# A change to a kernel

A Trainium2 kernel in raw Bass. Each change is traced through the code before it is run; then its result is given, and at the end why.

## The inputs

From the reference program:

~~~python
kernel_name = 'mk_xattn_ffn_d2_seqx_r4_8ca3ec'
~~~

The reference program's inputs, by name, type and shape:

~~~text
x: float32 [64, 128, 256]
ctx_1024: float32 [64, 128, 256]
L0_xattn_Wq: float32 [256, 256]
L0_xattn_bq: float32 [256]
L0_xattn_Wk: float32 [256, 256]
L0_xattn_bk: float32 [256]
L0_xattn_Wv: float32 [256, 256]
L0_xattn_bv: float32 [256]
L0_xattn_Wo: float32 [256, 256]
L0_xattn_bo: float32 [256]
L0_ffn_ln1_w: float32 [256]
L0_ffn_ln1_b: float32 [256]
L0_ffn_ln2_w: float32 [256]
L0_ffn_ln2_b: float32 [256]
L0_ffn_smha_sim: float32 [256, 8]
L0_ffn_smha_gates: float32 [8]
L0_ffn_q_proj: float32 [8, 256, 128]
L0_ffn_k_proj: float32 [8, 256, 128]
L0_ffn_v_proj: float32 [8, 256, 128]
L0_ffn_o_proj: float32 [8, 128, 256]
L0_ffn_moe_sim: float32 [256, 8]
L0_ffn_moe_gates: float32 [8]
L0_ffn_w1: float32 [8, 256, 256]
L0_ffn_w2: float32 [8, 256, 256]
L1_xattn_Wq: float32 [256, 256]
L1_xattn_bq: float32 [256]
L1_xattn_Wk: float32 [256, 256]
L1_xattn_bk: float32 [256]
L1_xattn_Wv: float32 [256, 256]
L1_xattn_bv: float32 [256]
L1_xattn_Wo: float32 [256, 256]
L1_xattn_bo: float32 [256]
L1_ffn_router_w: float32 [8, 256]
L1_ffn_router_b: float32 [8]
L1_ffn_expert_w: float32 [8, 256, 256]
L1_ffn_expert_b: float32 [8, 256]
~~~

## The kernel

This version passes the check below. Parts that the changes do not touch are left out, as marked.

~~~python
from collections import namedtuple
from contextlib import ExitStack
import numpy as np
import concourse.bass as bass
from concourse import mybir
F32 = mybir.dt.float32
F32R = mybir.dt.float32r
BF16 = mybir.dt.bfloat16
U32 = mybir.dt.uint32
I32 = mybir.dt.int32
ALU = mybir.AluOpType
ACT = mybir.ActivationFunctionType
AX = mybir.AxisListType
P = 128
C = 256
KT = C // P
H = 16
D = C // H
E = 8
HID = 128
# ... lines 21 to 26 left out
N_SEQ = 64
# ... lines 28 to 32 left out
def wait(eng, sem, value):
    if isinstance(value, int) and value <= 0:
        return
    eng.wait_ge(sem, value)
def is_(index, value):
    return isinstance(index, int) and index == value
def mm3(pe, out, left, right, first, last):
    pe.matmul(out, left[0], right[0], start=first, stop=False)
    pe.matmul(out, left[1], right[0], start=False, stop=False)
    return pe.matmul(out, left[0], right[1], start=False, stop=last)
def clear(nc, sems):
    with nc.Block() as block:
        @block.sync
        def _(sp):
            for sem in sems:
                sp.sem_clear(sem)
def constants():
# ... lines 50 to 58 left out
        for _ in range(3):
# ... lines 60 to 74 left out
    return {
# ... lines 76 to 83 left out
        "region": np.tile(np.arange(E) * (N_SEQ * P + P), (P, 1)),
        "token": np.arange(N_SEQ)[None, :] * P + k[:, None],
        "tiles": np.tile(np.arange(N_SEQ + E), (P, 1)),
        "rank": np.tile(np.arange(E, 0, -1), (P, 2, 1)),
# ... lines 88 to 95 left out
def layouts(a):
    on_partitions = lambda w: w.reshape(KT, P, -1).transpose(1, 0, 2).reshape(P, -1)
    def score_order(w):
        return w.reshape(-1, UNITS, 2, 2, D).transpose(0, 2, 1, 3, 4).reshape(w.shape)
    def value_order(w):
        return w.reshape(-1, 2, 2, UH, D).transpose(0, 2, 1, 3, 4).reshape(w.shape)
    def output_order(w):
        return w.reshape(KT, 2, UH, D, C).transpose(0, 2, 1, 3, 4).reshape(C, C)
    def attention_weights(wq, wk, wv, wo):
        return np.concatenate([on_partitions(w) for w in (score_order(wq), score_order(wk), value_order(wv),
                                                          output_order(wo))], 1)
    a = dict(a)
    for L in ("L0", "L1"):
        for n in ("bq", "bk"):
            a[f"{L}_xattn_{n}"] = score_order(a[f"{L}_xattn_{n}"])
        a[f"{L}_xattn_bv"] = value_order(a[f"{L}_xattn_bv"])
    n_seq = a["ctx_1024"].shape[0]
    ctx = a["ctx_1024"].reshape(n_seq // 2, 2, P, KT, P).transpose(0, 4, 3, 1, 2).reshape(n_seq // 2, P, KT * 2 * P)
# ... lines 114 to 120 stand in the diff
        "rows": np.concatenate([a[n] for n, _ in ROWS]),
        "columns": np.concatenate([on_partitions(columns[n]) for n, _ in COLUMNS], 1),
        "expert_b": expert_b,
        "weights0": attention_weights(*(w.T for w in L0)),
        "weights1": np.concatenate([on_partitions(w) for w in qkv] + [w for w in a["L0_ffn_o_proj"]], 1),
        "weights2": np.concatenate([on_partitions(w) for n in ("w1", "w2") for w in a[f"L0_ffn_{n}"]], 1),
        "weights3": attention_weights(*L1),
        "weights4": np.concatenate([on_partitions(w.T) for w in a["L1_ffn_expert_w"]], 1),
    }
def prepare(nc, S, name, pieces=(), norms=0, starts=()):
    hi_done = S.sem(f"{name}_hi")
    lo_done = S.sem(f"{name}_lo")
    step = S.sem(f"{name}_step")
    root = S.sem(f"{name}_root")
# ... lines 135 to 138 left out
    def rests(eng, some, by_pool):
        for n, (hi, lo, src) in some:
            if (n % 4 == 1 and n + 1 < len(pieces)) == by_pool:
                eng.wait_ge(hi_done, n + 1)
                eng.tensor_tensor(lo, src, hi.bitcast(F32), ALU.subtract).then_inc(lo_done, 1)
    with nc.Block() as block:
# ... lines 145 to 150 left out
        def _(act):
            def rounds(some):
                for _, (hi, _, src) in some:
                    act.activation(hi, src, ACT.Copy).then_inc(hi_done, 1)
# ... lines 155 to 198 left out
def attention_pieces(S, W):
    raw = S.raw[:, 0:4 * KT * C].rearrange("p (w k c) -> p w k c", w=4, k=KT)
    return [(W.hi[:, w], W.lo[:, w], raw[:, w]) for w in range(4)]
def attention(nc, S, L, ctx_dram, W, bias, counted, load_next):
    NP = S.n_seq // 2
    UP = 2 * UNITS
    with ExitStack() as mem:
        def sb(name, shape, dt=F32):
            return mem.enter_context(nc.sbuf_tensor(f"{L}_{name}", shape, dt))
        own_sems = []
        def sem(name):
            own_sems.append(mem.enter_context(nc.semaphore(f"{L}_{name}")))
            return own_sems[-1]
# ... lines 212 to 232 left out
        y_ps = S.bank[7].rearrange("p (s c) -> p s c", s=2)
        ctx_loaded = [sem("ctx_even_loaded"), sem("ctx_odd_loaded")]
        n_ready, bo_added, x_done = sem("n_ready"), sem("bo_added"), sem("x_done")
        tn_ready, nhi_ready, nlo_ready = sem("tn_ready"), sem("nhi_ready"), sem("nlo_ready")
        chi_ready, clo_ready = sem("chi_ready"), sem("clo_ready")
        q_made, k_made, v_made, y_made = sem("q_made"), sem("k_made"), sem("v_made"), sem("y_made")
        q_ready, kT_ready, v_ready, v_cleared = sem("q_ready"), sem("kT_ready"), sem("v_ready"), sem("v_cleared")
        halves_ready = sem("halves_ready")
        scores_ready, max_ready, exp_done = sem("scores_ready"), sem("max_ready"), sem("exp_done")
        pT_made, pT_ready, pv_done, o_kept = sem("pT_made"), sem("pT_ready"), sem("pv_done"), sem("o_kept")
        recip_done, recip_spread, recip_turned = sem("recip_done"), sem("recip_spread"), sem("recip_turned")
        o_done, o_ready, stats_done = sem("o_done"), sem("o_ready"), sem("stats_done")
# ... lines 245 to 254 left out
        with nc.Block() as block:
# ... lines 256 to 272 left out
            def _(pe):
                def turn_n(p):
                    wait(pe, n_ready, p + 1)
# ... lines 276 to 280 left out
                    last.then_inc(tn_ready, 1)
                def project_k(p, b):
                    pe.wait_ge(clo_ready, p + 1)
                    pe.wait_ge(nlo_ready, p + 1)
# ... lines 285 to 296 left out
                def project_q(p, m):
                    if m == 0:
                        pe.wait_ge(nlo_ready, p + 1)
# ... lines 300 to 304 left out
                def project_o(p, s):
# ... lines 306 to 314 left out
                    last.then_inc(y_made, 1)
                def score(p, b, s):
                    wait(pe, exp_done, UP * p + UNITS * s)
# ... lines 318 to 338 left out
                def turn_p(p, k):
                    wait(pe, exp_done, UP * p + k + 1)
# ... lines 341 to 403 left out
            def _(act):
                def round_n(p):
                    act.wait_ge(tn_ready, p + 1)
                    wait(act, q_made, 2 * p)
                    act.activation(nT[0][:], nT_ps, ACT.Copy).then_inc(nhi_ready, 1)
# ... lines 409 to 419 left out
                def exps(p, k):
# ... lines 421 to 425 left out
                    for i in range(UH):
                        last = act.activation(probs[:, k % 2, i, :], score_bank[u][:, i, :], ACT.Exp,
                                              bias=neg_max[:, u, i:i + 1], scale=-1.0,
                                              accum_out=sums[:, s, u // 2, i, u % 2:u % 2 + 1])
                    last.then_inc(exp_done, 1)
# ... lines 431 to 460 left out
            def _(dve):
                def norm(p):
                    wait(dve, tn_ready, p)
# ... lines 464 to 467 left out
                    last.then_inc(n_ready, 1)
                def rest_n(p):
                    dve.wait_ge(nhi_ready, p + 1)
                    dve.tensor_tensor(nT[1][:], nT_ps, nT[0][:].bitcast(F32), ALU.subtract).then_inc(nlo_ready, 1)
# ... lines 472 to 558 left out
            def _(pool):
                def rest_c(p, b):
                    pool.wait_ge(chi_ready, p + 1)
                    hi, lo = (t[:, b].rearrange("p k t -> p (k t)") for t in cT)
# ... lines 563 to 577 left out
                def normalize(p, s):
# ... lines 579 to 582 left out
                    hi, lo = (t[:, s].rearrange("p k t -> p (k t)") for t in oT)
# ... lines 584 to 604 left out
def gate_weights(nc, S, name, G, starts, chunks):
    step, squares, root = (S.sem(f"{name}_{n}") for n in ("step", "squares", "root"))
    with nc.sbuf_tensor(f"{name}_ones", [P, P], F32) as ones, nc.Block() as block:
# ... lines 608 to 612 left out
        def _(dve):
# ... lines 614 to 629 left out
            hi, lo = G.split[:, :, 0:E], G.split[:, :, E:2 * E]
# ... lines 631 to 646 left out
def gate_tiles(sb, n):
    one = {f: sb(f"gate_{f}", [P, n]) for f in ("square_sum", "squared", "rnorm", "peak", "none", "total")}
# ... lines 649 to 654 left out
        last = pe.matmul(out[:, 0:E], left[1][k], columns[:, k, 0:E], start=False, stop=k == KT - 1)
# ... lines 656 to 668 left out
        last = stt(T.partial[:, i, :], dots[:, i, E:2 * E], T.rnorm[:, i:i + 1], G.gates[:], ALU.mult, ALU.subtract)
    then(last)
    for i in each:
        last = stt(T.logit[:, i, :], dots[:, i, 0:E], T.rnorm[:, i:i + 1], T.partial[:, i, :], ALU.mult, ALU.add)
# ... lines 673 to 675 left out
        last = dve.max(T.best[:, i, :], T.logit[:, i, :])
# ... lines 677 to 687 left out
        last = dve.max(T.order[:, i, :], T.key[:, i, :])
# ... lines 689 to 694 left out
        last = ts(T.active[:, i, :], T.key[:, i, :], T.order[:, i, 1:2], T.none[:, i:i + 1], ALU.is_ge, ALU.mult)
# ... lines 696 to 702 left out
        last = ts(out[:, i, :], T.exp[:, i, :], T.total[:, i:i + 1], None, ALU.mult)
# ... lines 704 to 713 left out
def mixture_attention(nc, S, L, W, G, ln_w, ln_b, hs_dram, load_next):
    NS = S.n_seq
    Q3 = 3 * HID
    with ExitStack() as mem:
        def sb(name, shape, dt=F32):
            return mem.enter_context(nc.sbuf_tensor(f"{L}_{name}", shape, dt))
        own_sems = []
        def sem(name):
            own_sems.append(mem.enter_context(nc.semaphore(f"{L}_{name}")))
            return own_sems[-1]
# ... lines 724 to 753 left out
        M = named(**{n: sem(n) for n in names})
        hs_stored = [sem("hs_even_stored"), sem("hs_odd_stored")]
        has = lambda s, ahead: not any(is_(s, NS - 1 - d) for d in range(ahead))
        with nc.Block() as block:
# ... lines 758 to 769 left out
            def _(pe):
# ... lines 771 to 819 left out
                def step(s, b):
                    first, one, two = is_(s, 0), has(s, 1), has(s, 2)
# ... lines 822 to 849 left out
            def _(act):
# ... lines 851 to 902 left out
                def step(s, b):
                    first, one, two = is_(s, 0), has(s, 1), has(s, 2)
# ... lines 905 to 935 left out
            def _(dve):
# ... lines 937 to 992 left out
                def first_ln(s):
                    wait(dve, M.o_even_added, 4 * (s - 1) + 1)
                    dve.tensor_scalar(y[:], S.x[:, s, :], S.mean[:, bass.ds(s, 1)], S.rstd[:, bass.ds(s, 1)],
                                      ALU.subtract, ALU.mult).then_inc(M.y_ready, 1)
                def weigh_out(s, b, n):
                    dve.wait_ge(M.o_even_made, 2 * s + n // 2 + 1)
                    for i in range(2):
                        at = 4 * s + n + i
                        if n == 0 and i == 0:
                            dve.wait_ge(M.y_ready, s + 1)
# ... lines 1003 to 1005 left out
                        dve.scalar_tensor_tensor(hs_even[:], o_bank[0][:, i, :], rw_out[:, b, 2 * n + i:2 * n + i + 1],
                                                 (hs_even if n or i else y)[:], ALU.mult, ALU.add).then_inc(M.o_even_added, 1)
# ... lines 1008 to 1017 left out
                def step(s, b):
                    first, one, two, three = is_(s, 0), has(s, 1), has(s, 2), has(s, 3)
# ... lines 1020 to 1066 left out
            def _(pool):
                def root(s):
                    pool.wait_ge(M.guarded, s + 1)
                    wait(pool, M.gate_step, GATE_STEPS * (s - 1) + 2)
                    pool.tensor_tensor(T.rnorm[:], T.squared[:], S.minus_half[:, 0:T.n], ALU.pow).then_inc(M.rooted, 1)
                def affine(s, b):
                    pool.wait_ge(M.n_made, s + 1)
                    pool.tensor_tensor(normed[:, b, :], normed[:, b, :], ln_w[:], ALU.mult).then_inc(M.scaled, 1)
                    pool.wait_ge(M.scaled, s + 1)
                    pool.tensor_tensor(normed[:, b, :], normed[:, b, :], ln_b[:], ALU.add).then_inc(M.n_ready, 1)
# ... lines 1077 to 1088 left out
                def step(s, b):
                    first, one, two, three = is_(s, 0), has(s, 1), has(s, 2), has(s, 3)
# ... lines 1091 to 1119 left out
def mixture_mlp(nc, S, L, W, G, ln_w, ln_b, hs_dram, load_next):
    NS = S.n_seq
    NP = NS // 2
    with ExitStack() as mem:
        def sb(name, shape, dt=F32):
            return mem.enter_context(nc.sbuf_tensor(f"{L}_{name}", shape, dt))
        own_sems = []
        def sem(name):
            own_sems.append(mem.enter_context(nc.semaphore(f"{L}_{name}")))
            return own_sems[-1]
# ... lines 1130 to 1145 left out
        M = named(**{n: sem(n) for n in names})
        hs_loaded = [sem("hs_even_loaded"), sem("hs_odd_loaded")]
        has = lambda p, ahead: not any(is_(p, NP - 1 - d) for d in range(ahead))
        with nc.Block() as block:
# ... lines 1150 to 1161 left out
            def _(pe):
                def turn_n(p):
                    pe.wait_ge(M.n_ready, p + 1)
                    wait(pe, M.nlo_ready, p)
# ... lines 1166 to 1168 left out
                    last.then_inc(M.tn_ready, 1)
                def dot_gate(p, b):
                    pe.wait_ge(M.nlo_ready, p + 1)
                    wait(pe, M.gate_step, GATE_STEPS * (p - 1) + 2)
# ... lines 1173 to 1175 left out
                    last.then_inc(M.dots_made, 1)
                def up(p, b, e):
                    wait(pe, M.ihi_ready, E * p + e - 1)
                    if e == 0:
                        pe.wait_ge(M.nlo_ready, p + 1)
# ... lines 1181 to 1211 left out
            def _(act):
                def round_n(p, b):
                    act.wait_ge(M.tn_ready, p + 1)
                    wait(act, M.up_made, E * (p - 1))
                    act.activation(nT[0][:, b], nT_ps, ACT.Copy).then_inc(M.nhi_ready, 1)
                def squares(p):
                    act.wait_ge(M.n_ready, p + 1)
# ... lines 1219 to 1241 left out
            def _(dve):
                def norm(p, b):
                    dve.wait_ge(hs_loaded[b], 8 * (p - b) + 16)
                    wait(dve, M.tn_ready, p)
# ... lines 1246 to 1251 left out
                def rest_n(p, b):
                    dve.wait_ge(M.nhi_ready, p + 1)
                    dve.tensor_tensor(nT[1][:, b], nT_ps, nT[0][:, b].bitcast(F32), ALU.subtract).then_inc(M.nlo_ready, 1)
# ... lines 1255 to 1258 left out
                def gate_first(p):
                    dve.wait_ge(M.dots_made, p + 1)
# ... lines 1261 to 1270 left out
                def add(p, b, e):
# ... lines 1272 to 1277 left out
                    for s in range(2):
                        dve.scalar_tensor_tensor(total[:, b, s, :], out[:, s, :], rw[:, b, s, e:e + 1],
                                                 total[:, b, s, :] if e else S.x[:, 2 * p + s, :],
                                                 ALU.mult, ALU.add).then_inc(M.added, 1)
# ... lines 1282 to 1319 left out
            def _(pool):
                def root(p):
                    pool.wait_ge(M.guarded, p + 1)
                    wait(pool, M.gate_step, GATE_STEPS * (p - 1) + 2)
                    pool.tensor_tensor(T.rnorm[:], T.squared[:], S.minus_half[:, 0:T.n], ALU.pow).then_inc(M.rooted, 1)
                def gate_exp(p):
                    pool.wait_ge(M.gate_step, GATE_STEPS * p + GATE_BEFORE)
                    pool.tensor_tensor(T.exp[:], S.euler[:], T.shifted[:], ALU.pow).then_inc(M.gate_exp, 1)
                def affine(p):
                    pool.wait_ge(M.n_made, p + 1)
                    wide = lambda t: t[:].unsqueeze(1).broadcast_to([P, 2, C])
                    pool.tensor_tensor(normed[:], normed[:], wide(ln_w), ALU.mult).then_inc(M.scaled, 1)
                    pool.wait_ge(M.scaled, p + 1)
                    pool.tensor_tensor(normed[:], normed[:], wide(ln_b), ALU.add).then_inc(M.n_ready, 1)
                def step(p, b):
                    if has(p, 1):
                        root(p + 1)
                        gate_exp(p + 1)
                    if has(p, 2):
                        affine(p + 2)
                affine(0)
                root(0)
                gate_exp(0)
# ... lines 1343 to 1356 stand in the diff
        def sb(name, shape, dt=F32):
            return mem.enter_context(nc.sbuf_tensor(f"{L}_{name}", shape, dt))
        own_sems = []
        def sem(name):
            own_sems.append(mem.enter_context(nc.semaphore(f"{L}_{name}")))
            return own_sems[-1]
        normed = sb("normed", [P, 2, 2, C])
        nT = [sb("nT_hi", [P, 2, KT, 2 * P], F32R), sb("nT_lo", [P, 2, KT, 2 * P], F32R)]
        partial, logit, tied, exp, place = (sb(n, [P, GS, E]) for n in ("partial", "logit", "tied", "exp", "place"))
        chosen = sb("chosen", [P, NG, GS, E], BF16)
# ... lines 1367 to 1369 left out
        mine = sb("mine", [P, NG, E])
        so_far, so_far16 = sb("so_far", [P, NG, E]), sb("so_far16", [P, NG, E], BF16)
        ones16 = sb("ones16", [P, P], BF16)
        fill = sb("fill", [P, ROW])
        count, many = sb("count", [1, E]), sb("many", [1, E, TOKENS // P])
        sums = sb("sums", [1, 4, 2 * E])
        passed, passed_tiles = sb("passed", [1, TILES, E]), sb("passed_tiles", [1, TILES, E])
# ... lines 1377 to 1394 stand in the diff
        loaded = [sem(f"tile{b}_loaded") for b in range(NB)]
        sent = [sem(f"tile{b}_sent") for b in range(NB)]
# ... lines 1397 to 1402 stand in the diff
                sp.wait_ge(M.table_ready, 1)
                for e in range(E):
                    at = sp.value_load(fill_at[0:1, e:e + 1], min_val=0, max_val=E * REGION)
                    sp.dma_start(sorted_rows[bass.ds(at, P), :], fill[:]).then_inc(M.filled, 16)
                sp.wait_ge(M.scattered, 16 * S.n_seq)
                sp.wait_ge(M.filled, 16 * 2 * E)
                for t in range(TILES):
                    b = t % NB
                    at = sp.value_load(row_at[0:1, t:t + 1], min_val=0, max_val=E * REGION + (E - 1) * P)
                    wait(sp, sent[b], 16 * (t // NB))
                    sp.dma_start(tile[:, b, :], sorted_rows[bass.ds(at, P), :]).then_inc(loaded[b], 16)
                for b in range(NB):
                    sp.wait_ge(sent[b], 16 * ((TILES - 1 - b) // NB + 1))
            @block.tensor
            def _(pe):
                def turn_n(p):
                    pe.wait_ge(M.n_ready, 2 * p + 2)
                    wait(pe, M.nlo_ready, p - 1)
                    for k in range(KT):
                        for s in range(2):
                            last = pe.transpose(nT_ps[p % 2][:, k, s * P:(s + 1) * P], normed[:, p % 2, s, k * P:(k + 1) * P],
                                                S.ident[:])
                    last.then_inc(M.tn_ready, 1)
                def dot_router(p):
                    g = p // GROUP
                    pe.wait_ge(M.nlo_ready, p + 1)
                    wait(pe, M.dots_read, 2 * (g - 1))
# ... lines 1430 to 1432 left out
                    last.then_inc(M.dots_made, 1)
                def places(g):
# ... lines 1435 to 1437 left out
                    pe.matmul(flat(place_ps[g % 2]), S.before16, flat(chosen[:, g]), start=True, stop=True)
                    for s in range(GS - 1):
                        rest = GS - 1 - s
                        last = pe.matmul(place_ps[g % 2][:, s + 1:, :], ones16[:],
                                         chosen[:, g, s, :].unsqueeze(1).broadcast_to([P, rest, E]),
                                         start=False, stop=True, skip_group_check=True)
                    if g:
                        pe.wait_ge(M.so_far_ready, g)
                        last = pe.matmul(place_ps[g % 2], ones16[:],
                                         so_far16[:, g - 1, :].unsqueeze(1).broadcast_to([P, GS, E]),
                                         start=False, stop=True, skip_group_check=True)
                    last.then_inc(M.place_made, 1)
                turn_n(0)
                for p in range(NP):
# ... lines 1452 to 1486 stand in the diff
                def norm(p):
                    wait(act, M.tn_ready, p - 1)
                    for s in range(2):
                        n = 2 * p + s
                        act.activation(normed[:, p % 2, s, :], S.x[:, n, :], ACT.Identity, bias=S.rows[:, n, C:C + 1],
                                       scale=S.rstd[:, n:n + 1]).then_inc(M.n_ready, 1)
                def round_n(p):
# ... lines 1494 to 1524 stand in the diff
                tt = dve.tensor_tensor
                def rest_n(p):
                    dve.wait_ge(M.nhi_ready, p + 1)
                    tt(nT[1][:, p % 2], nT_ps[p % 2], nT[0][:, p % 2].bitcast(F32), ALU.subtract).then_inc(M.nlo_ready, 1)
                wide = lambda t: t[:].unsqueeze(2).broadcast_to([P, GS, E])
                over = lambda t: t.unsqueeze(1).broadcast_to([P, GS, E])
                def chain(signal, done):
# ... lines 1532 to 1537 left out
                def choose(g):
                    then = chain(M.gate_step, 6 * g)
                    dve.wait_ge(M.dots_made, GROUP * (g + 1))
                    tt(partial[:], dots_ps[g % 2][:, :, E:2 * E], over(R.bias[:]), ALU.add).then_inc(M.dots_read, 1)
                    dve.wait_ge(M.dots_read, 2 * g + 1)
                    tt(logit[:], dots_ps[g % 2][:, :, 0:E], partial[:], ALU.add).then_inc(M.dots_read, 1)
                    dve.wait_ge(M.dots_read, 2 * g + 2)
                    then(dve.tensor_reduce(top[:], logit[:], AX.X, ALU.max))
                    then(tt(tied[:], logit[:], wide(top), ALU.is_ge))
                    then(tt(tied[:], tied[:], over(S.rank[:, 0, :]), ALU.mult))
                    tt(logit[:], logit[:], wide(top), ALU.subtract).then_inc(M.logits_ready, 1)
                    then(dve.tensor_reduce(order[:], tied[:], AX.X, ALU.max))
                    tt(chosen[:, g], over(S.rank[:, 0, :]), wide(order), ALU.is_equal).then_inc(M.chosen_ready, 1)
                    dve.wait_ge(M.chosen_ready, g + 1)
                    then(dve.tensor_reduce(mine[:, g, :], chosen[:, g].rearrange("p s e -> p e s"), AX.X, ALU.add))
                    if g:
                        then(tt(so_far[:, g, :], so_far[:, g - 1, :], mine[:, g, :], ALU.add))
                    else:
                        then(dve.tensor_copy(so_far[:, g, :], mine[:, g, :]))
                    dve.tensor_copy(so_far16[:, g, :], so_far[:, g, :]).then_inc(M.so_far_ready, 1)
                def weigh(g):
                    then = chain(M.weighed, 3 * g)
                    dve.wait_ge(M.exp_done, g + 1)
# ... lines 1561 to 1570 left out
                def table():
# ... lines 1572 to 1587 left out
                    then(tt(begun[:], S.tiles[0:1, :], begun[:], ALU.subtract))
                    then(dve.tensor_scalar(row[:], expert[:], float(REGION), None, ALU.mult))
                    then(dve.scalar_tensor_tensor(row[:], begun[:], float(P), row[:], ALU.mult, ALU.add))
                    then(dve.tensor_copy(row_at[:], row[:]))
                    then(dve.tensor_scalar(expert[:], expert[:], float(E - 1), None, ALU.min))
                    then(dve.tensor_copy(expert_at[:], expert[:]))
                    then(tt(fill_row[:], count[:], S.region[0:1, :], ALU.add))
                    dve.tensor_copy(fill_at[:], fill_row[:]).then_inc(M.table_ready, 1)
                dve.memset(sums[:], 0.0).then_inc(M.set, 1)
                dve.memset(fill[:], 0.0).then_inc(M.set, 1)
                dve.wait_ge(M.set, 2)
                dve.memset(fill[:, ROW - 1:ROW].bitcast(U32), 1 << 20).then_inc(M.set, 1)
                dve.memset(ones16[:], 1.0)
# ... lines 1601 to 1631 stand in the diff
                    if t:
                        combine(t - 1)
                combine(TILES - 1)
            @block.gpsimd
            def _(pool):
                pool.wait_ge(M.meta, 3)
                for s in range(S.n_seq):
                    if s % GS == 0:
                        pool.wait_ge(M.slots_ready, s // GS + 1)
                        pool.wait_ge(M.weighed, 3 * (s // GS + 1))
                    pool.indirect_dma_start(sorted_rows, bass.IndirectOffsetOnAxis(slots[:, s:s + 1], 0),
                                            S.rows[:, s, :], None).then_inc(M.scattered, 16)
                for t in range(TILES):
                    b = t % NB
                    pool.wait_ge(M.y_ready, t + 1)
                    pool.indirect_dma_start(out_rows, bass.IndirectOffsetOnAxis(tile[:, b, ROW - 1:ROW].bitcast(U32), 0),
                                            tile[:, b, 0:C], None, bounds_check=TOKENS - 1, oob_is_err=False
                                            ).then_inc(sent[b], 16)
        clear(nc, own_sems)
def load_x(dma, S, a, n):
    at = slice(n * CHUNK, (n + 1) * CHUNK)
    dma.dma_start(S.x[:, at, :], a["x"][at].rearrange("s t c -> t s c")).then_inc(S.x_loaded[n], 16)
def x_stats(dve, S, n):
    dve.wait_ge(S.x_loaded[n], 16)
    for s in range(n * CHUNK, (n + 1) * CHUNK):
        last = dve.bn_stats(S.stats[:, s, :], S.x[:, s, :])
    last.then_inc(S.x_measured, 1)
def setup(nc, S, a):
    loaded, weights = S.sem("setup_loaded"), S.sem("weights0_loaded")
    S.x_loaded = [S.sem(f"x{n}_loaded") for n in range(S.n_seq // CHUNK)]
    S.x_measured = S.sem("x_measured")
    with nc.Block() as block:
        @block.sync
        def _(sp):
            sp.dma_start(S.columns[:], a["columns"]).then_inc(loaded, 16)
            sp.dma_start(S.row_tile[:], a["rows"].partition_broadcast(P)).then_inc(loaded, 16)
            sp.dma_start(S.constants[:], a["constants"]).then_inc(loaded, 16)
            sp.dma_start(S.raw[:, 0:4 * KT * C], a["weights0"]).then_inc(weights, 16)
# ... lines 1670 to 1686 left out
def program(nc, a, out, phases=5):
    with ExitStack() as mem:
        def sb(name, shape, dt=F32):
            return mem.enter_context(nc.sbuf_tensor(name, shape, dt))
        S = Named()
        S.n_seq = a["x"].shape[0]
        S.sem = lambda name: mem.enter_context(nc.semaphore(name))
        S.bank = [mem.enter_context(nc.psum_tensor(f"bank{n}", [P, 512], F32))[:] for n in range(8)]
        S.rows = sb("x_all", [P, S.n_seq, ROW])
        S.x = S.rows[:, :, 0:C]
        S.stats = sb("stats", [P, S.n_seq, 6])
        S.mean, S.var, S.root = (sb(n, [P, S.n_seq]) for n in ("mean", "var", "root"))
        S.rstd, S.rstd2 = sb("rstd", [P, S.n_seq]), sb("rstd2", [P, S.n_seq])
        S.raw = sb("raw_weights", [P, 2 * E * KT * C])
        S.carrier = sb("carrier", [P, 2])
# ... lines 1702 to 1706 left out
        S.constants = sb("constants", [P, sum(widths)])
        c = dict(zip(shapes, parts(S.constants, widths)))
        S.ident, S.hidden, S.head_half, S.minus_half = c["ident"], c["hidden"], c["head_half"], c["minus_half"]
        S.hide_q16, S.hide_k16, S.count_q16, S.count_k16, S.before16 = (
            c[n].bitcast(BF16) for n in ("hide_q", "hide_k", "count_q", "count_k", "before"))
        S.region, S.token, S.tiles = c["region"], c["token"], c["tiles"]
        S.rank, S.euler = (c[n].rearrange("p (s e) -> p s e", e=E) for n in ("rank", "euler"))
        S.row_tile = sb("rows", [P, sum(w for _, w in ROWS)])
        row = dict(zip([n for n, _ in ROWS], parts(S.row_tile, [w for _, w in ROWS])))
        S.columns = sb("columns", [P, KT * sum(w for _, w in COLUMNS)])
        column = dict(zip([n for n, _ in COLUMNS], parts(S.columns, [KT * w for _, w in COLUMNS])))
        by_expert = lambda name: column[name].rearrange("p (k e) -> p k e", k=KT)
        def gate(name):
            return named(sim=by_expert(f"{name}_sim"), work=sb(f"{name}_work", [P, KT, E]), norm=sb(f"{name}_norm", [P, E]),
                         split=sb(f"{name}_split", [P, KT, 2 * E], F32R)[:], gates=row[f"{name}_gates"])
# ... lines 1722 to 1725 left out
        R = named(raw=by_expert("L1_ffn_router_w"), split=sb("router_split", [P, KT, 2 * E], F32R)[:],
                  bias=row["L1_ffn_router_b"])
        hs_dram = nc.dram_tensor("hs", a["x"].shape, F32).ap()
        def weights(own, name, shape):
            return [own.enter_context(nc.sbuf_tensor(f"{name}_{part}", shape, F32R)) for part in ("hi", "lo")]
        weights_loaded = [S.sem(f"weights{n}_loaded") for n in range(1, 5)]
        def load_weights(n):
            def start(dma):
                source = a[f"weights{n}"]
                dma.dma_start(S.raw[:, 0:source.shape[1]], source).then_inc(weights_loaded[n - 1], 16)
# ... lines 1736 to 1738 left out
        with ExitStack() as own:
            W = Named()
# ... lines 1741 to 1749 left out
        if phases >= 2:
            with ExitStack() as own:
                W = Named()
                W.hi, W.lo = weights(own, "W1", [P, E, KT, 3 * HID])
                W.o_hi, W.o_lo = weights(own, "W1_o", [P, E, C])
                raw = S.raw[:, 0:E * KT * 3 * HID].rearrange("p (e k w) -> p e k w", e=E, k=KT)
# ... lines 1756 to 1758 left out
                mixture_attention(nc, S, "M1", W, attention_gate, *ln1, hs_dram, load_weights(2))
        if phases >= 3:
            with ExitStack() as own:
                W = Named()
                W.hi, W.lo = weights(own, "W2", [P, 2, E, KT, C])
                raw = S.raw[:].rearrange("p (w e k c) -> p w e k c", w=2, e=E, k=KT)
                prepare(nc, S, "W2", [(W.hi[:, w, e:e + 2], W.lo[:, w, e:e + 2], raw[:, w, e:e + 2])
                                      for w in range(2) for e in range(0, E, 2)], norms=1)
                mixture_mlp(nc, S, "M2", W, mlp_gate, *ln2, hs_dram, load_weights(3))
        if phases >= 4:
            with ExitStack() as own:
                W = Named()
                W.hi, W.lo = weights(own, "W3", [P, 4, KT, C])
                prepare(nc, S, "W3", attention_pieces(S, W), norms=1)
                attention(nc, S, "L1", a["ctx"], W, B["L1_xattn"], False, load_weights(4))
# ... lines 1774 to 1787 stand in the diff
    stored = S.sem("out_stored")
    with nc.Block() as block:
        @block.sync
        def _(sp):
            sp.dma_start(out.rearrange("s t c -> t s c"), S.x[:]).then_inc(stored, 16)
            sp.wait_ge(stored, 16)
def kernel(**inputs):
# ... lines 1795 to 1798 left out
    for name, value in layouts({n: np.asarray(v) for n, v in inputs.items()}).items():
        value = np.ascontiguousarray(value)
# ... lines 1801 to 1805 left out
~~~

## The check

Each version is built for the chip and then run in the instruction-level simulator with its race detector on. The run must end, and the outputs must be finite and agree with the reference within bounds. A version can fail by a data race, a semaphore race, a deadlock, NaN or inf, wrong values, a read of memory that it has not written, or a refusal by the build. The simulator fills memory that was never written with NaN and refuses most reads of bytes that still belong to an earlier tile.

## Change 1, to the kernel above

~~~diff
--- before.py
+++ after.py
@@ -114,7 +114,7 @@
     L0, L1 = ([a[f"{L}_xattn_{n}"] for n in ("Wq", "Wk", "Wv", "Wo")] for L in ("L0", "L1"))
     qkv = np.concatenate([a[f"L0_ffn_{n}_proj"] for n in "qkv"], 2)
     columns = {**a, "L1_ffn_router_w": a["L1_ffn_router_w"].T}
-    expert_b = np.concatenate([a["L1_ffn_expert_b"].reshape(1, E * C), np.ones((1, P), np.float32)], 1)
+    expert_b = a["L1_ffn_expert_b"].reshape(E * C)
     return {
         "x": a["x"], "ctx": ctx,
         "constants": np.concatenate([c.reshape(P, -1).astype(np.float32) for c in constants().values()], 1),
@@ -1343,14 +1343,15 @@
                 affine(1)
                 parities(pool, NP, step)
         clear(nc, own_sems)
-def routed_experts(nc, S, L, W, R, out_dram):
+def routed_experts(nc, S, L, W, R, bias_dram, out_dram):
     NP = S.n_seq // 2
-    GROUP = 8
+    GROUP = 4
     GS, NG = 2 * GROUP, NP // GROUP
     TOKENS = S.n_seq * P
     REGION = TOKENS + P
     TILES = TOKENS // P + E
-    NB = 6
+    NB, NT = 10, 3
+    WARM = 28
     sorted_rows = nc.dram_tensor(f"{L}_sorted", [E * REGION + E * P, ROW], F32).ap()
     out_rows = out_dram.rearrange("s t c -> (s t) c")
     with ExitStack() as mem:
@@ -1377,18 +1378,21 @@
         expert, begun, row = (sb(n, [1, TILES]) for n in ("expert", "begun", "row"))
         expert_at, row_at, fill_at = sb("expert_at", [1, TILES], I32), sb("row_at", [1, TILES], I32), sb("fill_at", [1, E], I32)
         fill_row = sb("fill_row", [1, E])
-        bias_hi, bias_lo = sb("bias_hi", [1, E, C], F32R), sb("bias_lo", [1, E, C], F32R)
-        one = sb("one", [1, P], F32R)
+        room = S.raw[0:2, E * KT * C:].rearrange("p (n c) -> p n c", n=2)
+        bias_row, bias_hi = room[:, 0, :], room[:, 1, :].bitcast(F32R)
+        bias = sb("bias", [2, E, C], F32R)
+        minus_one = sb("minus_one", [2, P], F32R)
         tile = sb("tile", [P, NB, ROW])
-        m_normed = sb("m_normed", [P, 2, C])
-        mT = [sb("mT_hi", [P, 2, KT, P], F32R), sb("mT_lo", [P, 2, KT, P], F32R)]
+        m_normed = sb("m_normed", [P, NT, C])
+        mT = [sb("mT_hi", [P, NT, KT, P], F32R), sb("mT_lo", [P, NT, KT, P], F32R)]
         nT_ps = [S.bank[n].rearrange("p (k t) -> p k t", k=KT) for n in range(2)]
         dots_ps = [S.bank[2 + n][:, 0:GS * 2 * E].rearrange("p (s e) -> p s e", s=GS) for n in range(2)]
         place_ps = [S.bank[4 + n][:, 0:GS * E].rearrange("p (s e) -> p s e", s=GS) for n in range(2)]
         count_ps = S.bank[6][:, 0:E]
-        mT_ps = [S.bank[n][:, 0:KT * P].rearrange("p (k t) -> p k t", k=KT) for n in range(2)]
-        y_ps = [S.bank[2 + n][:, 0:C] for n in range(2)]
-        names = ("set bias_rounded bias_split shifted meta n_ready tn_ready nhi_ready nlo_ready dots_made dots_read gate_step logits_ready exp_done "
+        mT_ps = [S.bank[n][:, 0:KT * P].rearrange("p (k t) -> p k t", k=KT) for n in (0, 1, 5)]
+        y_ps = [S.bank[2 + n][:, 0:C] for n in range(NT)]
+        spare = S.bank[7]
+        names = ("set bias_loaded bias_rounded bias_split whi_ready wlo_ready shifted meta n_ready tn_ready nhi_ready nlo_ready dots_made dots_read gate_step logits_ready exp_done "
                  "chosen_ready so_far_ready place_made place_step slots_ready weighed count_made table_step table_ready "
                  "scattered filled m_ready mT_made mhi_ready mlo_ready y_made y_ready").split()
         M = named(**{n: sem(n) for n in names})
@@ -1397,6 +1401,7 @@
         with nc.Block() as block:
             @block.sync
             def _(sp):
+                sp.dma_start(bias_row, bias_dram.partition_broadcast(2)).then_inc(M.bias_loaded, 16)
                 sp.wait_ge(M.set, 3)
                 for e in range(E):
                     sp.dma_start(sorted_rows[E * REGION + e * P:E * REGION + (e + 1) * P, :], fill[:]).then_inc(M.filled, 16)
@@ -1452,35 +1457,39 @@
                     if p + 1 < NP:
                         turn_n(p + 1)
                     dot_router(p)
-                    if p >= GROUP and p % GROUP == 4:
+                    if p >= GROUP and p % GROUP == 1:
                         places(p // GROUP - 1)
                 places(NG - 1)
                 pe.wait_ge(M.so_far_ready, NG)
                 pe.matmul(count_ps, ones16[:], so_far16[:, NG - 1, :], start=True, stop=True).then_inc(M.count_made, 1)
                 def turn_m(t):
                     pe.wait_ge(M.m_ready, t + 1)
-                    wait(pe, M.mlo_ready, t - 1)
+                    wait(pe, M.mlo_ready, t - NT + 1)
                     for k in range(KT):
-                        last = pe.transpose(mT_ps[t % 2][:, k, :], m_normed[:, t % 2, k * P:(k + 1) * P], S.ident[:])
+                        last = pe.transpose(mT_ps[t % NT][:, k, :], m_normed[:, t % NT, k * P:(k + 1) * P], S.ident[:])
                     last.then_inc(M.mT_made, 1)
                 def times_w(t):
                     e = pe.value_load(expert_at[0:1, t:t + 1], min_val=0, max_val=E - 1)
                     pick = lambda w, k: w[:, k, bass.ds(e, 1), :].rearrange("p e c -> p (e c)")
-                    bias = lambda w: w[:, bass.ds(e, 1), :].rearrange("p e c -> p (e c)")
-                    wait(pe, M.y_ready, t - 1)
-                    pe.matmul(y_ps[t % 2], one[:], bias(bias_hi), start=True, stop=False)
-                    pe.matmul(y_ps[t % 2], one[:], bias(bias_lo), start=False, stop=False)
+                    wait(pe, M.y_ready, t - NT + 1)
+                    pe.matmul(y_ps[t % NT], minus_one[:], bias[:, bass.ds(e, 1), :].rearrange("p e c -> p (e c)"),
+                              start=True, stop=False)
                     pe.wait_ge(M.mlo_ready, t + 1)
                     for k in range(KT):
-                        last = mm3(pe, y_ps[t % 2], [m[:, t % 2, k, :] for m in mT],
+                        last = mm3(pe, y_ps[t % NT], [m[:, t % NT, k, :] for m in mT],
                                    [pick(w, k) for w in (W.hi, W.lo)], False, k == KT - 1)
                     last.then_inc(M.y_made, 1)
                 pe.wait_ge(M.table_ready, 1)
                 pe.wait_ge(M.bias_split, 1)
+                pe.wait_ge(M.wlo_ready, E)
+                pe.wait_ge(M.scattered, 16 * (S.n_seq - 4))
+                for _ in range(WARM):
+                    pe.matmul(spare, ones16[:], chosen[:].rearrange("p g s e -> p (g s e)"), start=True, stop=True)
                 turn_m(0)
+                turn_m(1)
                 for t in range(TILES):
-                    if t + 1 < TILES:
-                        turn_m(t + 1)
+                    if t + 2 < TILES:
+                        turn_m(t + 2)
                     times_w(t)
             @block.scalar
             def _(act):
@@ -1494,31 +1503,36 @@
                     act.wait_ge(M.tn_ready, p + 1)
                     wait(act, M.dots_made, p - 1)
                     act.activation(nT[0][:, p % 2], nT_ps[p % 2], ACT.Copy).then_inc(M.nhi_ready, 1)
+                def round_w(e):
+                    act.activation(W.hi[:, :, e, :], W.raw[:, e], ACT.Copy).then_inc(M.whi_ready, 1)
                 act.wait_ge(M.meta, 1)
                 norm(0)
                 for p in range(NP):
                     if p + 1 < NP:
                         norm(p + 1)
                     round_n(p)
-                    if p % GROUP == 2 and p > GROUP:
+                    if p % GROUP == 0 and p:
                         act.wait_ge(M.logits_ready, p // GROUP)
                         act.activation(exp[:], logit[:], ACT.Exp).then_inc(M.exp_done, 1)
+                    if 10 <= p < 10 + 2 * E and p % 2 == 0:
+                        round_w((p - 10) // 2)
                 act.wait_ge(M.logits_ready, NG)
                 act.activation(exp[:], logit[:], ACT.Exp).then_inc(M.exp_done, 1)
                 def norm_m(t):
                     b = t % NB
                     act.wait_ge(loaded[b], 16 * (t // NB + 1))
-                    wait(act, M.mT_made, t - 1)
-                    act.activation(m_normed[:, t % 2, :], tile[:, b, 0:C], ACT.Identity, bias=tile[:, b, C:C + 1],
+                    wait(act, M.mT_made, t - NT + 1)
+                    act.activation(m_normed[:, t % NT, :], tile[:, b, 0:C], ACT.Identity, bias=tile[:, b, C:C + 1],
                                    scale=tile[:, b, C + 1:C + 2]).then_inc(M.m_ready, 1)
                 def round_m(t):
                     act.wait_ge(M.mT_made, t + 1)
-                    wait(act, M.y_made, t - 1)
-                    act.activation(mT[0][:, t % 2], mT_ps[t % 2], ACT.Copy).then_inc(M.mhi_ready, 1)
+                    wait(act, M.y_made, t - NT + 1)
+                    act.activation(mT[0][:, t % NT], mT_ps[t % NT], ACT.Copy).then_inc(M.mhi_ready, 1)
                 norm_m(0)
+                norm_m(1)
                 for t in range(TILES):
-                    if t + 1 < TILES:
-                        norm_m(t + 1)
+                    if t + 2 < TILES:
+                        norm_m(t + 2)
                     round_m(t)
             @block.vector
             def _(dve):
@@ -1601,31 +1615,40 @@
                 dve.scalar_tensor_tensor(S.rows[:, :, C], S.mean[:], -1.0, S.rstd[:], ALU.mult, ALU.mult).then_inc(M.meta, 1)
                 dve.tensor_copy(S.rows[:, :, C + 1], S.rstd[:]).then_inc(M.meta, 1)
                 dve.tensor_copy(S.rows[:, :, C + 3].bitcast(U32), S.token).then_inc(M.meta, 1)
-                dve.tensor_copy(one[:], S.bias_row[0:1, E * C:E * C + P]).then_inc(M.bias_rounded, 1)
-                dve.tensor_copy(bias_hi[:].rearrange("p e c -> p (e c)"), S.bias_row[0:1, 0:E * C]).then_inc(M.bias_rounded, 1)
-                dve.wait_ge(M.bias_rounded, 2)
-                tt(bias_lo[:].rearrange("p e c -> p (e c)"), S.bias_row[0:1, 0:E * C],
-                   bias_hi[:].rearrange("p e c -> p (e c)").bitcast(F32), ALU.subtract).then_inc(M.bias_split, 1)
+                def split_bias():
+                    dve.wait_ge(M.bias_loaded, 16)
+                    dve.tensor_scalar(minus_one[:], S.ident[0:2, :], 0.0, -1.0, ALU.mult, ALU.add).then_inc(M.bias_rounded, 1)
+                    dve.tensor_copy(bias_hi, bias_row).then_inc(M.bias_rounded, 1)
+                    dve.wait_ge(M.bias_rounded, 2)
+                    dve.scalar_tensor_tensor(bias[:].rearrange("p e c -> p (e c)"), bias_hi.bitcast(F32), S.ident[0:2, 1:2],
+                                             bias_row, ALU.mult, ALU.subtract).then_inc(M.bias_split, 1)
+                def rest_w(e):
+                    dve.wait_ge(M.whi_ready, e + 1)
+                    tt(W.lo[:, :, e, :], W.raw[:, e], W.hi[:, :, e, :].bitcast(F32), ALU.subtract).then_inc(M.wlo_ready, 1)
                 for p in range(NP):
                     rest_n(p)
                     g = p // GROUP - 1
+                    if g >= 0 and p % GROUP == 0:
+                        choose(g)
                     if g >= 0 and p % GROUP == 1:
-                        choose(g)
-                    if g >= 0 and p % GROUP == 3:
                         weigh(g)
-                    if g >= 0 and p % GROUP == 5:
+                    if g >= 0 and p % GROUP == 2:
                         address(g)
+                    if 11 <= p < 11 + 2 * E and p % 2 == 1:
+                        rest_w((p - 11) // 2)
+                    if p == 9:
+                        split_bias()
                 choose(NG - 1)
                 weigh(NG - 1)
                 address(NG - 1)
                 table()
                 def rest_m(t):
                     dve.wait_ge(M.mhi_ready, t + 1)
-                    tt(mT[1][:, t % 2], mT_ps[t % 2], mT[0][:, t % 2].bitcast(F32), ALU.subtract).then_inc(M.mlo_ready, 1)
+                    tt(mT[1][:, t % NT], mT_ps[t % NT], mT[0][:, t % NT].bitcast(F32), ALU.subtract).then_inc(M.mlo_ready, 1)
                 def combine(t):
                     b = t % NB
                     dve.wait_ge(M.y_made, t + 1)
-                    dve.scalar_tensor_tensor(tile[:, b, 0:C], y_ps[t % 2], tile[:, b, C + 2:C + 3], tile[:, b, 0:C],
+                    dve.scalar_tensor_tensor(tile[:, b, 0:C], y_ps[t % NT], tile[:, b, C + 2:C + 3], tile[:, b, 0:C],
                                              ALU.mult, ALU.add).then_inc(M.y_ready, 1)
                 for t in range(TILES):
                     rest_m(t)
@@ -1774,14 +1797,10 @@
         if phases >= 5:
             with ExitStack() as own:
                 W = Named()
-                S.bias_row = own.enter_context(nc.sbuf_tensor("bias_row", [1, E * C + P], F32))
                 W.hi, W.lo = weights(own, "W4", [P, KT, E, C])
-                raw = S.raw[:, 0:E * KT * C].rearrange("p (e k c) -> p e k c", e=E, k=KT)
-                bias_loaded = S.sem("bias_loaded")
-                prepare(nc, S, "W4", [(W.hi[:, :, e, :], W.lo[:, :, e, :], raw[:, e]) for e in range(E)], norms=1,
-                        starts=(lambda sp: sp.dma_start(S.bias_row[:], a["expert_b"]).then_inc(bias_loaded, 16),
-                                lambda sp: sp.wait_ge(bias_loaded, 16)))
-                routed_experts(nc, S, "M4", W, R, out)
+                W.raw = S.raw[:, 0:E * KT * C].rearrange("p (e k c) -> p e k c", e=E, k=KT)
+                prepare(nc, S, "ln4", norms=1)
+                routed_experts(nc, S, "M4", W, R, a["expert_b"], out)
         else:
             store(nc, S, out)
 def store(nc, S, out):
~~~

### Trace

1. Hunks in order.
- `layouts`: `expert_b` becomes 1-D, 2048 floats; the row of ones goes.
- `routed_experts` head: new argument `bias_dram`, `GROUP` 8 to 4 (GS=8, NG=8), `NB` 6 to 10, `NT=3`, `WARM=28`.
- Buffers: `room` in `S.raw`, `bias`, `minus_one`, three slots of `m_normed`/`mT`; `mT_ps` in banks 0, 1, 5, `y_ps` in 2, 3, 4, `spare` in 7; semaphores `bias_loaded`, `whi_ready`, `wlo_ready`.
- SP: one bias DMA in front.
- PE: `places` at p%4==1; `turn_m`/`times_w` modulo 3; one bias matmul; waits on `wlo_ready` and on `scattered` at `16 * (S.n_seq - 4)`; 28 warm matmuls; two tiles ahead.
- ACT: `round_w`, exp at p%4==0, `norm_m` two ahead.
- DVE: `split_bias`, `rest_w`, earlier choose/weigh/address, modulo 3 in the tail.
- `program`: `prepare(nc, S, "ln4", norms=1)` without pieces, `W.raw`, no `bias_row`.

2. Bias bytes. `S.raw` has 2*8*2*256 = 8192 columns. `room` takes 4096 to 8191 of two partitions, 2048 floats in each of two rows. `weights4` is 8*512 = 4096 columns, loaded at 0:4096, so the two do not overlap. `bias_dram.partition_broadcast(2)` gives [2, 2048], and `bias_row` has that shape; `a["rows"]` is 1-D too. DVE waits `M.bias_loaded` 16, the only DMA on that semaphore, so its full count means that it landed.

3. Bias arithmetic. `minus_one` is ident*0 - 1 = -1. `bias` is hi*ident[0:2,1:2] - row. Row 0 has ident[0,1]=0 and gives -b, rounded on writing. Row 1 has ident[1,1]=1 and gives hi - b. Times -1 and summed over K=2: hi + (b - hi) = b. `bias_rounded` 2 orders both writes before the read, and `bias_split` 1 reaches PE. The SBUF operands start at partition 0, and the matmul operands are written as F32R.

4. Weights split inside the phase. `round_w(e)` runs at ACT p=10,12,...,24 (e=0..7); `rest_w(e)` at DVE p=11,...,25 waits `whi_ready` e+1. Both counts reach 8, and PE waits `wlo_ready` E. `W.raw[:, e]` and `W.hi[:, :, e, :]` are both [P,2,256]. Where `weights_loaded[3]` is waited for stands in left-out lines; the old call had no wait for it in `starts` either. The body of `prepare` with empty pieces is also left out.

5. Groups of four: can the new places form a cycle? First group, p=4: DVE does `rest_n(4)`, then `choose(0)` on `dots_made` 4, given by PE's `dot_router(3)`. ACT at p=4 has already issued `norm(5)` and `round_n(4)` when it waits `logits_ready` 1, so nothing that choose needs is behind that wait. PE at p=5 does `turn_n(6)`, `dot_router(5)` on `nlo_ready` 6, then `places(0)`. DVE's p=5 first gives `rest_n(5)`, then `weigh(0)` on `exp_done` 1. At p=6 `address(0)` needs `places(0)`, which no longer depends on DVE's p=6. In the middle, p=12: `rest_w(0)` at p=11 needs only ACT p=10, and choose(2) follows. Last: p=28 to 30 handle g=6, and the calls after the loop handle g=7. `logit` is rewritten by choose(g+1) only after weigh(g) waited `exp_done` g+1. `dots_ps[g % 2]` is guarded by `dots_read` 2*(g-1). No cycle appears. The place waits are partly in left-out lines.

6. Tail with NT=3. turn_m(3) writes bank 0 after `mlo_ready` 1, so after rest_m(0). norm_m(3) waits `mT_made` 1, so turn_m(0) has read slot 0. round_m(3) waits `y_made` 1, so times_w(0) is done. times_w(3) waits `y_ready` 1, so combine(0) has read bank 2. At t=30, turn_m(32) waits `mlo_ready` 30, satisfied by rest_m(29), which needs nothing later. At t=71 no turn is issued and times_w(71) waits `mlo_ready` 72. ACT's norm_m(t+2) needs turn_m(t-1), already issued by PE. The slots are covered and there is no deadlock.

7. Bank reuse. Bank 5 was `place_ps[1]`, last read by address(7); bank 4 by address(6). turn_m and times_w come after `table_ready` 1, which DVE gives after both. Bank 7 has no other user in this phase. The warm matmul writes 512 columns from `chosen` (8*8*8 bf16) after `so_far_ready` 8, so every group is written. All 28 writes are PE's, in order.

8. Space: about 25 KiB per partition goes (`bias_row`, `bias_hi`, `bias_lo`, `one`), about 9 KiB comes for the bias, 4 KiB for tiles and 3 KiB for the third slots. Net smaller.

9. Next, `pe.wait_ge(M.scattered, 16 * (S.n_seq - 4))`. The value is 960. Pool issues 64 indirect DMAs, each `.then_inc(M.scattered, 16)`, total 1024, gated only by `slots_ready` and `weighed` every eight. For s=56..63 nothing stands between the issues, so eight can be in flight at once. Is it fixed which increments make 960? The Trainium skill, on DMA, says the 16 engines finish independently and that two DMAs in flight on one semaphore let a later one's early completions fill an earlier one's count. Nothing orders DMAs across engines. So 960 can be met with parts of scatters 60..63 in place of parts of 56..59; the last increments are not ordered against this wait.

10. Is it closed elsewhere? SP's `sp.wait_ge(M.scattered, 16 * S.n_seq)` is the full total and is unambiguous; it guards the loads from `sorted_rows`. PE's wait guards no data: only the warm matmuls follow, and the tiles are gated by `loaded[b]`. So no byte is wrong. Yet the rule concerns the wait itself, not its use. Other printed DMA waits are single in-flight or full totals, such as `loaded[b]`, `sent[b]`, `x{n}_loaded` and `filled` at 16*2*E. This is the only printed wait part-way through a stream of DMAs.

11. Weighing. Values, banks, slots and space all trace clean. The one fault found is the wait at 960, which different DMA increments can meet; it occurs on the single way through the program. The doubt is whether the detector takes increments of one Pool queue as ordered, and the Trainium skill gives no such order. The forecast is a semaphore race at that wait; failing that, a pass, with the bank 5 write by turn_m(2) as its riskiest access, closed by `pe.wait_ge(M.table_ready, 1)`.

Verdict before the run: it fails with a semaphore race (chance of passing: 42 in 100).

### Result

The version failed with a semaphore race.

~~~text
SemaphoreRace: PE (I-14663) waits for semaphore $195 M4_scattered >= 960, which can be met by Pool (I-18920) (incremented it to 16), Pool (I-18923) (incremented it to 32), Pool (I-18926) (incremented it to 48), Pool (I-18929) (incremented it to 64), Pool (I-18932) (incremented it to 80), Pool (I-18935) (incremented it to 96), Pool (I-18938) (incremented it to 112), Pool (I-18941) (incremented it to 128), Pool (I-18946) (incremented it to 144), Pool (I-18949) (incremented it to 160), Pool (I-18952) (incremented it to 176), Pool (I-18955) (incremented it to 192), Pool (I-18958) (incremented it to 208), Pool (I-18961) (incremented it to 224), Pool (I-18964) (incremented it to 240), Pool (I-18967) (incremented it to 256), Pool (I-18972) (incremented it to 272), Pool (I-18975) (incremented it to 288), Pool (I-18978) (incremented it to 304), Pool (I-18981) (incremented it to 320), Pool (I-1898
~~~

## Trying a fix

Step 9 found it: PE's wait on M4_scattered >= 960 can be met by various Pool increments, since 64 reach 1024; the message is cut. Giving the last four scatters their own semaphore makes 960 a full total and keeps the early warm matmuls; waiting for 1024 would not.

~~~diff
--- before.py
+++ after.py
@@ -1395,5 +1395,5 @@
         names = ("set bias_loaded bias_rounded bias_split whi_ready wlo_ready shifted meta n_ready tn_ready nhi_ready nlo_ready dots_made dots_read gate_step logits_ready exp_done "
                  "chosen_ready so_far_ready place_made place_step slots_ready weighed count_made table_step table_ready "
-                 "scattered filled m_ready mT_made mhi_ready mlo_ready y_made y_ready").split()
+                 "scattered last_scattered filled m_ready mT_made mhi_ready mlo_ready y_made y_ready").split()
         M = named(**{n: sem(n) for n in names})
         loaded = [sem(f"tile{b}_loaded") for b in range(NB)]
@@ -1410,5 +1410,6 @@
                     at = sp.value_load(fill_at[0:1, e:e + 1], min_val=0, max_val=E * REGION)
                     sp.dma_start(sorted_rows[bass.ds(at, P), :], fill[:]).then_inc(M.filled, 16)
-                sp.wait_ge(M.scattered, 16 * S.n_seq)
+                sp.wait_ge(M.scattered, 16 * (S.n_seq - 4))
+                sp.wait_ge(M.last_scattered, 16 * 4)
                 sp.wait_ge(M.filled, 16 * 2 * E)
                 for t in range(TILES):
@@ -1664,5 +1665,6 @@
                         pool.wait_ge(M.weighed, 3 * (s // GS + 1))
                     pool.indirect_dma_start(sorted_rows, bass.IndirectOffsetOnAxis(slots[:, s:s + 1], 0),
-                                            S.rows[:, s, :], None).then_inc(M.scattered, 16)
+                                            S.rows[:, s, :], None
+                                            ).then_inc(M.scattered if s < S.n_seq - 4 else M.last_scattered, 16)
                 for t in range(TILES):
                     b = t % NB
~~~

Sixty scatters give exactly 960 and four give exactly 64, so PE's wait and both SP waits need every increment on their semaphores. SP still loads sorted rows only after all 64 scatters. One more semaphore is used, cleared with the others. The main doubt is a fault the first one hid, most likely around the wait for the W4 weights, which rests on left-out lines. Chance of passing: 85 in 100.

The patched version passed the check.

The run confirms that the split ends the race; not run on a chip, the patched version was simulated only. It cures the fault: `M.scattered` now totals 60 × 16 = 960 and `M.last_scattered` 4 × 16 = 64, so no later scatter can fill PE's count. SP still awaits all 64 scatters. PE still need not wait for the last four scatters before the warm matmuls; the cost is one more semaphore. The forecast's worry about the W4 weights rested on left-out lines; no such fault showed.

## Why change 1 failed

A DMA increment that a wait for other DMAs' increments does not count is safe only when it is ordered after the wait or after the increments that the wait counted. Those of scatters 60 to 63 were ordered after neither, because nothing in Pool's scatter loop waits for a scatter to finish. The Trainium skill's DMA page gives the ground: the engines finish independently. Before the change the only printed wait on `M.scattered` was SP's full total, which no other increment could fill.

Likely only the checker objects: in the printed code PE's wait merely paces the `WARM` matmuls, which read `ones16` and `chosen`, while tiles are gated through `loaded[b]` and SP's full total. A chip was not run.

The trace in hindsight. The forecast was right. Step 9 decided it, and the deciding arithmetic there holds. Two claims are false. Step 9's "gated only by `slots_ready` and `weighed`" omits `pool.wait_ge(M.meta, 3)`. Step 10's "the only printed wait part-way through a stream of DMAs" overlooks `dve.wait_ge(hs_loaded[b], 8 * (p - b) + 16)`, and does not fit the rising `loaded[b]` waits, which step 10 itself lists as single in flight. Step 9 also stopped at eight scatters in flight, though no printed wait limits it to eight. Steps 4 and 5 rested partly on left-out lines. The result settles step 11's doubt: the detector does not treat the scatters' increments on Pool's queue as ordered. The patched version passed, which agrees with step 11's "Values, banks, slots and space all trace clean".

To carry over. When a change adds a wait for part of the total on a semaphore shared by many DMAs, check whether later DMAs can be in flight before that count is met; if so, even a wait used only for pacing needs a cure: for example a wait for the full total, those later DMAs moved to another semaphore, or those DMAs ordered after the wait or after the increments that it counts.
